# A change to a kernel

A Trainium2 kernel in raw Bass. Each change is traced through the code before it is run; then its result is given, and at the end why.

## The kernel

This version passes the check below. Parts that the changes do not touch are left out, as marked.

~~~python
import concourse.bass as bass
from concourse import mybir
from contextlib import ExitStack
class Chain:
    def __init__(self, engine, sem, base=0):
        self.engine, self.sem, self.base, self.n = engine, sem, base, 0
    def link(self, instruction):
        self.n += 1
        instruction.then_inc(self.sem, 1)
        self.engine.wait_ge(self.sem, self.base + self.n)
def reuse(engine, sem, n):
    if not (isinstance(n, int) and n == 0):
        engine.wait_ge(sem, n)
def at(k, each, offset):
    return k * each + offset
# ... lines 16 to 25 left out
def gnn_kernel(nc, x, src, dst, edge, W1, b1, g1, be1, W2, b2, g2, be2, W3, b3, eps1, out):
# ... lines 27 to 32 left out
    ds = bass.ds
    P = 128
    NODES, D = x.shape
    EDGES = edge.shape[0]
    EPS = 1e-5
    TG = 5
    EG = TG * P
    S = 5
    G = EDGES // EG
    SB = G // S
    WIN = 48
    NW = -(-NODES // WIN)
    HC = TG * D
    NP = 125
    NT = NODES // NP
    CT = 4
    CN = CT * NP
    PT = S * CT
    PIECES = NT // PT
    CHUNKS = NT // CT
    TABLE_POOL = 3 * NODES // 4
    BODY = 4 * S
    BODIES = G // BODY
# ... lines 56 to 61 left out
    x_v = x.rearrange("(p t) c -> p t c", p=NP)
# ... lines 63 to 65 left out
    counts_dram = nc.dram_tensor("counts_scratch", (NODES,), fp32, kind="Internal").ap()
    shares_dram = nc.dram_tensor("shares_scratch", (NODES,), fp32, kind="Internal").ap()
# ... lines 68 to 70 left out
    ctx = ExitStack()
    with ctx:
        def sb(where, name, shape, dt=fp32):
            return where.enter_context(nc.sbuf_tensor(name, shape, dt))
        in_use = []
        def sem(name):
            in_use.append(nc.alloc_semaphore(name))
            return in_use[-1]
        def sems(name):
            return [sem(f"{name}{s}") for s in range(S)]
# ... lines 81 to 84 left out
        steps = ctx.enter_context(nc.semaphore("steps"))
        def carry_wait(engine):
            engine.sem_inc(steps, 1)
        gathered_x = [ctx.enter_context(nc.semaphore(f"gathered_x{s}")) for s in range(2 * S)]
        gathered_x1 = [ctx.enter_context(nc.semaphore(f"gathered_x1{s}")) for s in range(2 * S)]
        gathered_general = ctx.enter_context(nc.semaphore("gathered_general"))
        table = sb(ctx, "table", [P, NODES + WIN])
        x_nodes = sb(ctx, "x_nodes", [NP, NT * D])
        src_idx = sb(ctx, "src_idx", [P, (SB + 1) * S * TG], int32)
        rel5 = sb(ctx, "rel5", [P, G, TG])
        base_all = sb(ctx, "base_all", [P, G])
        base_row = sb(ctx, "base_row", [1, SB, 8], int32)
        idx_ring = sb(ctx, "idx_ring", [P, S, TG], int32)
        ident = sb(ctx, "ident", [P, P])
        halves = sb(ctx, "halves", [P, P])
        window = sb(ctx, "window", [P, WIN])
        flag = sb(ctx, "flag", [1, 1], int32)
# ... lines 102 to 118 left out
        PS = ctx.enter_context(nc.psum_tensor("PS", [P, 8, 512], fp32))
        def banks(first, n, parts, cols):
            return PS[0:parts, first:first + n, :].rearrange("p b c -> p (b c)")[:, 0:cols]
        WORD = 4
        TABLE_AT = 16512
        table_bytes = table[0:D, 0:NODES].bitcast(mybir.dt.uint8)
        x3 = x_nodes[:, :].rearrange("p (t c) -> p t c", c=D)
        table_t = table[:, 0:NODES].rearrange("f (p t) -> f t p", t=NT)
        idx_flat = idx_ring[:, :, :].rearrange("p s j -> p (s j)")
        EVERY = S
        PERIODS = BODY // EVERY
        COPIED_SLOT = EVERY + 4
        BY_DVE, BY_ACT = 4, 3
        STEP = 32
# ... lines 133 to 140 stand in the diff
            return [dve.snap(reg, min_val=0, max_val=NODES - 1) for reg in pair_regs[two]]
# ... lines 142 to 164 left out
        s_x = sem("s_x")
# ... lines 166 to 169 left out
        with ExitStack() as here:
# ... lines 171 to 191 left out
                    def _(sp):
                        sp.dma_start(src_rows[:, :], src_v).then_inc(s_src, 16)
                        sp.dma_start(dst_rows[:, :], dst_v).then_inc(s_dst, 16)
                        sp.dma_start(base_in[:, :], first_v, allow_slow_non_contiguous=True).then_inc(s_first, 16)
                        sp.dma_start(x_nodes[:, :], x_v.rearrange("p t c -> p (t c)")).then_inc(s_x, 16)
                        sp.wait_ge(at_made, 2)
                        sp.dma_start(copied_at_dram, at_rows[:, :, :]).then_inc(copied_at_stored, 16)
# ... lines 199 to 225 left out
                    def _(pe):
                        pe.wait_ge(s_ident, 1)
                        for q in range(S):
                            pe.wait_ge(src_float, q + 1)
                            if q >= 2:
                                pe.wait_ge(pieces_taken, q - 1)
                            turn_indices(pe, q, q, index_tiles(src_rows), pieces_put)
# ... lines 233 to 254 left out
            Z = sb(here, "Z", [P, RING, TG, 2 * D])
# ... lines 256 to 260 left out
            off = sb(here, "off", [P, 1])
# ... lines 262 to 267 stand in the diff
            dst_taken = sem("dst_taken")
# ... lines 269 to 275 left out
            count_added = sem("count_added")
# ... lines 277 to 279 left out
            zt_taken = sem("zt_taken")
            dense_done = sem("dense_done")
# ... lines 282 to 291 left out
            with nc.Block() as block:
                @block.sync
                def _(sp):
                    def body(k, slots):
                        for s in range(slots):
                            if isinstance(k, int) and k == 0 and s == RING:
                                sp.wait_ge(copied_at_stored, 16)
                                for row in range(2):
                                    sp.dma_start(copied_at[row * PERIODS:(row + 1) * PERIODS, :, :],
                                                 copied_at_dram[1:, row, :].rearrange("(k t) p -> t k p", t=PERIODS)
                                                 ).then_inc(copied_at_loaded, 16)
# ... lines 303 to 309 stand in the diff
                        r = g % RING
                        if g >= RING:
# ... lines 312 to 322 stand in the diff
                    for q in range(S):
# ... lines 324 to 339 left out
                    def turn_rows(k, s):
# ... lines 341 to 351 stand in the diff
                        pe.wait_ge(zt_taken, at(k, BODY, s + 1))
                        if ab == 0:
# ... lines 354 to 357 left out
                        if alone:
                            nc.tensor.matmul(PS[D:P, bank, 0:HC], W1_sb[:, :], ZT[:, s % 2, HC:2 * HC],
# ... lines 360 to 377 stand in the diff
                    pe.wait_ge(var_in, 1)
# ... lines 379 to 381 left out
                def _(act):
# ... lines 383 to 386 left out
                    def body(k, slots):
                        for s in range(slots):
                            act.wait_ge(rows_done, at(k, BODY, s + 1))
                            wait_at(act, dense_done, k, BODY, s - 1)
# ... lines 391 to 396 stand in the diff
                    act.dma_start(h_dram[G - 1], h_ring[0:D, 2, :]).then_inc(h_stored[2], 16)
# ... lines 398 to 402 left out
                def _(dve):
# ... lines 404 to 435 left out
                    def one_hot(k, s):
                        wait_at(dve, dense_done, k, BODY, s + 1 - 10)
                        nc.vector.tensor_tensor(
                            hot[:, s // 2 % 5, s % 2, :, :], window[:, :].unsqueeze(1).to_broadcast([P, TG, WIN]),
                            rel5[:, ds(at(k, BODY, s), 1), :].rearrange("p g t -> p (g t)").unsqueeze(2)
# ... lines 441 to 448 stand in the diff
                        for c in range(2):
                            nc.vector.bn_stats(stats[:, ds(at(k, 120, 12 * q + 6 * c), 6)],
                                               PS[:, bank + c, 0:HC]).then_inc(stats_done, 1)
# ... lines 452 to 457 left out
                    def body(k, slots):
                        firsts = {}
                        for q in range(slots // 2):
                            for t in range(-(-2 * q // S), (2 * q + 1) // S + 1):
                                firsts[t] = load_pair_windows(dve, at(k, 4, t), t % 2)
                            one_hot(k, 2 * q + 2)
# ... lines 464 to 469 stand in the diff
                            dve.wait_ge(dense_done, G)
                            nc.vector.bn_stats(stats[:, 6 * (G - 1):6 * G], PS[:, bank, 0:HC]).then_inc(stats_done, 1)
                            count(k, 2 * q, firsts[0])
                            dve.wait_ge(h_stored[q % 5], 32 * k)
                            nc.vector.tensor_scalar(h_ring[0:D, q % 5, :].rearrange("p (c e) -> p c e", c=2),
                                                    PS[0:D, bank:bank + 2, 0:HC], b1c[0:D, :], None,
                                                    ALU.add).then_inc(h_ready, 1)
# ... lines 477 to 482 stand in the diff
                    dve.wait_ge(mean_put, 1)
# ... lines 484 to 496 left out
        def pass_b(here):
            hT = sb(here, "hT", [P, 5, EG])
            mT = sb(here, "mT", [P, 5, EG])
            msg = sb(here, "msg", [P, 5, TG, 2, D])
            hot = sb(here, "hot", [P, 5, 2, TG, WIN])
# ... lines 502 to 504 left out
            rows_dve = sem("rows_dve")
            rows_act = sem("rows_act")
# ... lines 507 to 518 stand in the diff
                        for q in range(slots // 2):
# ... lines 520 to 581 left out
                def _(dve):
# ... lines 583 to 601 left out
                    def body(k, slots):
# ... lines 603 to 610 left out
                        for q in range(slots // 2):
                            pair = (2 * (q - BEHIND), 2 * (q - BEHIND) + 1)
                            one_hot(k, q + 1, 1 if slots < BODY and q + 1 == slots // 2 else 2)
                            load_behind(pair)
# ... lines 615 to 642 stand in the diff
            silu_done = sem("gb_silu_done")
            turned = sem("gb_turned")
            msg_ready = sem("gb_msg_ready")
            hot_ready = sem("gb_hot_ready")
# ... lines 647 to 653 stand in the diff
                def _(sp):
                    with sp.If(sp.value_load(flag[0:1, 0:1], min_val=0, max_val=1) > 0):
                        with sp.Fori(0, G) as g:
                            sp.wait_ge(silu_done, g + 1)
                            sp.dma_start(h_slot[:, :], h_dram[g]).then_inc(h_in, 16)
                @block.scalar
                def _(act):
                    with act.If(act.value_load(flag[0:1, 0:1], min_val=0, max_val=1) > 0):
                        act.sem_inc(silu_done, 1)
                        with act.Fori(0, G) as g:
                            act.wait_ge(h_in, g * 16 + 16)
                            act.wait_ge(turned, g + 1)
                            act.activation(silu_slot[:, :], h_slot[:, :], ACT.Silu, bias=shift_col[0:D, :],
                                           scale=scale_col[0:D, :]).then_inc(silu_done, 1)
# ... lines 668 to 674 stand in the diff
                            pe.wait_ge(silu_done, g + 2)
# ... lines 676 to 682 left out
                            carry_wait(pe)
                            with pe.Fori(0, NW) as w:
# ... lines 685 to 704 stand in the diff
                            outside(dve, chain, cur, rel5[:, ds(g, 1), :].rearrange("p a t -> p (a t)"),
                                    base_all[:, ds(g, 1)], P)
                            carry_wait(dve)
                            with dve.Fori(0, NW) as w:
# ... lines 709 to 714 left out
                                dve.wait_ge(hot_ready, g * NW + w + 1)
                                nc.vector.tensor_scalar(cur[:, 0, :], cur[:, 0, :], -float(WIN), None,
# ... lines 717 to 724 stand in the diff
        def halves_of(put, i):
# ... lines 726 to 744 left out
        def shares_of(var, i):
            return var[:, i * PT:(i + 1) * PT].unsqueeze(2).to_broadcast(wide_z)
# ... lines 747 to 754 stand in the diff
            root = sb(here, "root_n", [D, 1])
            act_ring = sb(here, "act_ring", [D, S, CN])
# ... lines 757 to 773 stand in the diff
# ... lines 774 to 788 left out
# ... lines 789 to 809 stand in the diff
                        else:
                            sp.wait_ge(x1_by_dve, i + 1 - POOL_PIECES)
                        sp.dma_start(x1_v[:, i * PT * D:(i + 1) * PT * D],
                                     x_nodes[:, i * PT * D:(i + 1) * PT * D]).then_inc(x1_stored, 16)
# ... lines 814 to 825 stand in the diff
# ... lines 826 to 832 left out
                    for i in range(POOL_PIECES):
# ... lines 834 to 836 left out
                        nc.gpsimd.tensor_tensor(piece(i), piece(i), shares_of(var_z, i),
# ... lines 838 to 860 stand in the diff
                                pe.wait_ge(h2_ready, (i - 1) * S + s + 1)
                            nc.tensor.matmul(PS[0:D, s, 0:CN].rearrange("f (t p) -> f t p", t=CT),
                                             W2_sb[:, :], table_t[:, ds((i * S + s) * CT, CT), :],
                                             start=True, stop=True).then_inc(h2_put, 1)
# ... lines 865 to 868 left out
                    for i in range(PIECES):
                        if i >= 2:
                            pe.wait_ge(n_z_ready, i - 1)
                        for s in range(S):
                            pe.wait_ge(act_ready[s], i + 1)
                            for t in range(CT):
                                last = nc.tensor.transpose(halves_of(PS, i)[:, s * CT + t, :],
                                                           act_ring[:, s, t * NP:(t + 1) * NP], ident[0:D, 0:D])
# ... lines 877 to 892 stand in the diff
                            carry_wait(act)
                            act.activation(table_t[0:D, ds((i * S + s) * CT, CT), :],
                                           PS[0:D, s, 0:CN].rearrange("f (t p) -> f t p", t=CT),
                                           ACT.Identity, bias=b2c[:, :]).then_inc(h2_ready, 1)
# ... lines 897 to 919 left out
                    deviation(PIECES - 2, PIECES - 1)
# ... lines 921 to 931 stand in the diff
                        nc.vector.tensor_tensor(sums, sums, shares[D:P, n, :], ALU.mult).then_inc(means_done, 1)
                    def turn(i):
                        for s in range(S):
                            k = i * S + s
                            dve.wait_ge(h2_ready, k + 1)
                            nc.vector.bn_stats(stats[:, ds(k * 6, 6)], table_t[0:D, ds(k * CT, CT), :]
                                               ).then_inc(h2_stats, 1)
# ... lines 939 to 970 left out
        with ExitStack() as here:
# ... lines 972 to 975 left out
            SUMS = 4
# ... lines 977 to 980 left out
            dve_copied = sem("dve_copied")
            act_copied = sem("act_copied")
# ... lines 983 to 992 left out
            def by_engine(k, s):
# ... lines 994 to 1011 stand in the diff
                return table_t[0:D, c * CT:(c + 1) * CT, :].rearrange("f (u a) p -> f u a p", a=2)[:, :, odd, :]
            with nc.Block() as block:
                @block.sync
                def _(sp):
                    def load(k, s):
                        wait_at(sp, sum_put, k, BODY, s + 1 - RING)
                        sp.dma_start(E[:, s % RING, :, :], edge_v[at(k, BODY, s)]).then_inc(e_loaded[s % RING], 16)
                    def body(k, slots):
                        for s in range(slots):
                            load(k, s)
                    all_bodies(sp, body)
# ... lines 1023 to 1089 left out
                def _(act):
                    def body(k, slots):
                        for s in range(slots):
                            act.wait_ge(sum_put, at(k, BODY, s + 1))
                            wait_at(act, summed, k, BODY, s + 1 - RING)
# ... lines 1095 to 1103 stand in the diff
                    act.wait_ge(x1T_odd, CHUNKS)
                    act.wait_ge(x1T_even, CHUNKS)
# ... lines 1106 to 1108 left out
                def _(dve):
# ... lines 1110 to 1120 left out
                    def body(k, slots):
                        for s in range(slots):
                            if s % S == 0:
                                load_windows(dve, at(k, 4, s // S))
                                firsts = windows_of_turn(dve)
                            if not (slots < BODY and s + AHEAD >= slots):
# ... lines 1127 to 1135 stand in the diff
                    nc.vector.tensor_scalar(W3T[0:D, :], W3T[0:D, :], eps1c[0:D, :], None, ALU.mult)
# ... lines 1137 to 1160 left out
                def _(sp):
                    with sp.If(sp.value_load(flag[0:1, 0:1], min_val=0, max_val=1) > 0):
                        with sp.Fori(0, G) as g:
                            sp.wait_ge(msg_ready, g + 1)
                            sp.dma_start(E[:, :, :], edge_v[g]).then_inc(e_in, 16)
# ... lines 1166 to 1177 left out
                def _(act):
                    with act.If(act.value_load(flag[0:1, 0:1], min_val=0, max_val=1) > 0):
                        act.sem_inc(msg_ready, 1)
                        with act.Fori(0, G) as g:
                            act.wait_ge(sum_in, g + 1)
                            act.wait_ge(added, g * NW + 1)
                            act.activation(msg[:, :, :], E[:, :, :], ACT.Relu).then_inc(msg_ready, 1)
# ... lines 1185 to 1246 left out
                def _(sp):
                    for i in range(PIECES):
                        sp.wait_ge(y_ready, i + 1)
                        sp.dma_start(out_v[:, i * PT * D:(i + 1) * PT * D],
                                     x_nodes[:, i * PT * D:(i + 1) * PT * D]).then_inc(y_stored, 16)
                    sp.wait_ge(y_stored, 16 * PIECES)
                @block.tensor
                def _(pe):
                    for i in range(PIECES):
                        if i >= 2:
                            pe.wait_ge(biased, i - 1)
                        for t in range(PT):
                            last = nc.tensor.matmul(halves_of(PS, i)[:, t, :], table_t[:, i * PT + t, :], W3T[:, :],
                                                    start=True, stop=True)
                        last.then_inc(lin_put, 1)
# ... lines 1262 to 1321 left out
~~~

## The check

Each version is built for the chip and then run in the instruction-level simulator with its race detector on. The run must end, and the outputs must be finite and agree with the reference within bounds. A version can fail by a data race, a semaphore race, a deadlock, NaN or inf, wrong values, a read of memory that it has not written, or a refusal by the build. The simulator fills memory that was never written with NaN and refuses most reads of bytes that still belong to an earlier tile.

## Change 1, to the kernel above

~~~diff
--- before.py
+++ after.py
@@ -133,8 +133,33 @@
         copied_at = sb(ctx, "copied_at", [2 * PERIODS, BODIES, P], int32)
         copied_at_stored = ctx.enter_context(nc.semaphore("copied_at_stored"))
         copied_at_loaded = ctx.enter_context(nc.semaphore("copied_at_loaded"))
+        counts_out = ctx.enter_context(nc.semaphore("counts_out"))
+        shares_out = ctx.enter_context(nc.semaphore("shares_out"))
         copied_at_dram = nc.dram_tensor("copied_at_scratch", (SB, 2, P), int32, kind="Internal").ap()
         COPIED = [g for g in range(COPIED_SLOT, G, EVERY)]
+        def copy_rows(engine, kind, row, k, T, step, copy, to, copied):
+            row = PERIODS * row + T
+            _, columns = nc.values_load_multi_w_load_instructions(
+                copied_at[row:row + 1, ds(at(k, 1, 0), 1), step * STEP:(step + 1) * STEP].rearrange("o a n -> o (a n)"),
+                [kind], min_val=TABLE_AT, max_val=TABLE_AT + WORD * (NODES - 1),
+                skip_runtime_bounds_check_because="src holds numbers of nodes")
+            for n, column in enumerate(columns):
+                last = copy(to[:, T % 2, step * STEP + n:step * STEP + n + 1].bitcast(mybir.dt.uint8),
+                            table_bytes[:, ds(column - TABLE_AT, WORD)])
+            if step == P // STEP - 1:
+                last.then_inc(copied, 1)
+        def by_act(to, of):
+            return nc.scalar.activation(to, of, ACT.Copy)
+        def by_dve(to, of):
+            return nc.vector.tensor_copy(to, of)
+        def outside(dve, chain, cur, rel, base, parts):
+            one = cur[:, 1, :]
+            chain.link(nc.vector.tensor_scalar(cur[:, 0, :], rel, 0.0, None, ALU.is_lt))
+            chain.link(nc.vector.tensor_scalar(one, rel, float(WIN - 1), None, ALU.is_gt))
+            chain.link(nc.vector.tensor_tensor(cur[:, 0, :], cur[:, 0, :], one, ALU.add))
+            chain.link(nc.vector.tensor_scalar(one, rel, base, 1.0, ALU.add, ALU.add))
+            chain.link(nc.vector.tensor_tensor(cur[:, 0, :], cur[:, 0, :], one, ALU.mult))
+            chain.link(nc.vector.tensor_scalar(cur[:, 0, :], cur[:, 0, :], -1.0, None, ALU.add))
         window_regs = [nc.vector.alloc_register(f"window_reg{s}") for s in range(S)]
         pair_regs = [[nc.vector.alloc_register(f"window_reg_{two}_{s}") for s in range(S)] for two in range(2)]
         def pair_windows(dve, two):
@@ -262,6 +287,39 @@
             var = sb(here, "var", [P, 1])
             ones_bf = sb(here, "ones_bf", [P, D], bf16)
             hot = sb(here, "hot_a", [P, 5, 2, TG, WIN], bf16)
+            rows_dve = sb(here, "a_rows_by_dve", [D, 2, P])
+            rows_act = sb(here, "a_rows_by_act", [D, 2, P])
+            hot_out = sb(here, "hot_outside", [P, TG, WIN], bf16)
+            cur_out = sb(here, "cur_outside", [P, 2, TG])
+            A_COPIED_SLOT = BODY + 4
+            TURN_FROM = 2
+            dve_copied = sem("a_dve_copied")
+            act_copied = sem("a_act_copied")
+            x_put = sem("a_x_put")
+            x_ready = sem("a_x_ready")
+            sums_zeroed = sem("sums_zeroed")
+            counts_done = sem("counts_done")
+            ga_hot_ready = sem("ga_hot_ready")
+            ga_summed = sem("ga_summed")
+            ga_added = sem("ga_added")
+            ga_moved_on = sem("ga_moved_on")
+            ga_chain = sem("ga_chain")
+            def by_engine(k, s):
+                return s % EVERY == COPIED_SLOT % EVERY and not (isinstance(k, int) and k * BODY + s < A_COPIED_SLOT)
+            def copied_count(k, s):
+                return at(k, PERIODS, (s - COPIED_SLOT % EVERY) // EVERY - (PERIODS - 1))
+            def chunks_of(k, s):
+                if not (isinstance(k, int) and k == 0):
+                    return ()
+                return [c for c in (2 * (s - TURN_FROM), 2 * (s - TURN_FROM) + 1) if 0 <= c < CHUNKS]
+            def x_bank(c):
+                return 2 * ((TURN_FROM + c // 2) % 2) + c % 2
+            def xT_put(c, odd):
+                return PS[odd * D:(odd + 1) * D, x_bank(c), 0:2 * NP].rearrange("f (u p) -> f u p", p=NP)
+            def xT_rows(c, odd):
+                return table_t[0:D, c * CT:(c + 1) * CT, :].rearrange("f (u a) p -> f u a p", a=2)[:, :, odd, :]
+            def copies_in_turn(k, s):
+                return EVERY * (PERIODS - 1) <= s if isinstance(k, int) and k == 0 else k is not BODIES
             dst_float = sem("dst_float")
             first_float = sem("first_float")
             dst_put = sem("dst_put")
@@ -303,7 +361,9 @@
                             wait_at(sp, rows_done, k, BODY, s + 1 - RING)
                             sp.dma_start(Z[:, s % RING, :, D:2 * D], edge_v[at(k, BODY, s)]).then_inc(e_loaded[s % RING], 16)
                     all_bodies(sp, body)
-                    sp.wait_ge(s_x, 16)
+                    sp.wait_ge(counts_done, 1)
+                    sp.dma_start(counts_dram.rearrange("(o n) -> o n", o=1), table[D:D + 1, 0:NODES]).then_inc(counts_out, 16)
+                    sp.wait_ge(sums_zeroed, 1)
                 @block.gpsimd
                 def _(pool):
                     for g in range(G):
@@ -312,11 +372,15 @@
                             pool.wait_ge(rows_done, g + 1 - RING)
                             carry_wait(pool)
                         for j in range(TG):
+                            if g >= A_COPIED_SLOT and g in COPIED and j in (BY_DVE, BY_ACT):
+                                continue
                             n = g * TG + j
                             nc.gpsimd.indirect_dma_start(
                                 out=Z[:, r, j, 0:D], out_offset=None, in_=x,
                                 in_offset=bass.IndirectOffsetOnAxis(ap=src_idx[:, n:n + 1], axis=0)
                             ).then_inc(gathered[r], 16)
+                    pool.wait_ge(counts_out, 16)
+                    nc.gpsimd.memset(table[D:P, :], 0.0).then_inc(sums_zeroed, 1)
                 @block.tensor
                 def _(pe):
                     pe.wait_ge(dst_float, 1)
@@ -341,11 +405,39 @@
                         r = s % RING
                         wait_at(pe, zt_taken, k, BODY, s - 1)
                         pe.wait_ge(e_loaded[r], at(k, 32, 16 * (s // RING) + 16))
-                        pe.wait_ge(gathered[r], at(k, 32 * TG, 16 * TG * (s // RING) + 16 * TG))
+                        put = banks(2 * (s % 2), 2, P, EG)
+                        for c in chunks_of(k, s - 2):
+                            pe.wait_ge(x_ready, 2 * (c + 1))
+                        own = (BY_DVE, BY_ACT) if by_engine(k, s) else ()
+                        for j, copied, rows in ((BY_DVE, dve_copied, rows_dve), (BY_ACT, act_copied, rows_act)):
+                            if j in own:
+                                pe.wait_ge(copied, copied_count(k, s))
+                                nc.tensor.matmul(put[D:P, j * P:(j + 1) * P], Z[:, r, j, D:2 * D], ident[:, :],
+                                                 start=True, stop=True)
+                                nc.tensor.matmul(put[0:D, j * P:(j + 1) * P], ident[0:D, 0:D],
+                                                 rows[:, s // EVERY % 2 ^ 1, :], start=True, stop=True)
+                        pe.wait_ge(gathered[r], gathered_by(k, s))
                         for j in range(TG):
-                            last = nc.tensor.transpose(banks(2 * (s % 2), 2, P, EG)[:, j * P:(j + 1) * P],
-                                                       Z[:, r, j, :], ident[:, :])
+                            if j not in own:
+                                last = nc.tensor.transpose(put[:, j * P:(j + 1) * P], Z[:, r, j, :], ident[:, :])
                         last.then_inc(rows_done, 1)
+                    def gathered_by(k, s):
+                        if s % EVERY != COPIED_SLOT % EVERY:
+                            return at(k, 32 * TG, 16 * TG * (s // RING) + 16 * TG)
+                        if isinstance(k, int):
+                            g = k * BODY + s
+                            return sum(48 if c >= A_COPIED_SLOT else 16 * TG for c in range(g % RING, g + 1, RING))
+                        return at(k, 2 * 48, 48 * (s // RING + 1) + 2 * (16 * TG - 48))
+                    def turn_x(k, s):
+                        if chunks_of(k, s):
+                            pe.wait_ge(s_x, 16)
+                            pe.wait_ge(zt_taken, s + 1)
+                        for c in chunks_of(k, s):
+                            for u in range(2):
+                                last = nc.tensor.transpose(PS[:, x_bank(c), u * NP:(u + 1) * NP],
+                                                           x_nodes[:, (4 * c + 2 * u) * D:(4 * c + 2 * u + 2) * D],
+                                                           ident[0:NP, 0:NP])
+                            last.then_inc(x_put, 1)
                     def dense(k, s, alone):
                         q, ab = s // 2, s % 2
                         bank = 4 + 2 * (q % 2)
@@ -360,18 +452,31 @@
                                              start=True, stop=True)
                         pe.wait_ge(hot_ready, at(k, BODY, s + 1))
                         for j in range(TG):
-                            last = nc.tensor.matmul(PS[0:D, bank + ab, HC:HC + WIN], ones_bf[:, :],
+                            last = nc.tensor.matmul(PS[D:P, bank + ab, HC:HC + WIN], ones_bf[:, :],
                                                     hot[:, q % 5, ab, j, :], start=(j == 0), stop=(j == TG - 1))
                         last.then_inc(dense_done, 1)
                     def body(k, slots):
                         for s in range(slots):
                             if not (slots < BODY and s == slots - 1):
                                 turn_rows(k, s + 1)
+                            turn_x(k, s)
                             dense(k, s, slots < BODY and s == slots - 1)
                     turn_rows(0, 0)
                     all_bodies(pe, body)
                     pe.wait_ge(count_added, G)
                     pe.wait_ge(h_ready, PAIRS + 1)
+                    with pe.If(pe.value_load(flag[0:1, 0:1], min_val=0, max_val=1) > 0):
+                        pe.sem_inc(ga_summed, 1)
+                        with pe.Fori(0, G) as g:
+                            pe.wait_ge(ga_moved_on, g * NW + 1)
+                            carry_wait(pe)
+                            with pe.Fori(0, NW) as w:
+                                pe.wait_ge(ga_hot_ready, g * NW + w + 1)
+                                pe.wait_ge(ga_added, g * NW + w + 1)
+                                for j in range(TG):
+                                    last = nc.tensor.matmul(PS[D:P, 1, 0:WIN], ones_bf[:, :], hot_out[:, j, :],
+                                                            start=(j == 0), stop=(j == TG - 1))
+                                last.then_inc(ga_summed, 1)
                     pe.wait_ge(mean_in, 1)
                     nc.tensor.matmul(PS[:, 6, 0:1], halves[:, :], moments[:, 0:1], start=True,
                                      stop=True).then_inc(mean_put, 1)
@@ -391,6 +496,16 @@
                             act.activation(ZT[:, s % 2, :], banks(2 * (s % 2), 2, P, EG), ACT.Copy).then_inc(zt_taken, 1)
                             if s % 2 == 1 and not (isinstance(k, int) and k == 0 and s == 1):
                                 store(k, s // 2 - 1)
+                            for c in chunks_of(k, s):
+                                act.wait_ge(x_put, c + 1)
+                                for odd in range(2):
+                                    act.activation(xT_rows(c, odd), xT_put(c, odd), ACT.Copy).then_inc(x_ready, 1)
+                            if slots == BODY and s % EVERY < P // STEP and copies_in_turn(k, s):
+                                if isinstance(k, int) and s == EVERY * (PERIODS - 1):
+                                    act.wait_ge(x_ready, 2 * CHUNKS)
+                                    act.wait_ge(copied_at_loaded, 32)
+                                copy_rows(act, mybir.EngineType.Activation, 1, k, s // EVERY, s % EVERY, by_act, rows_act,
+                                          act_copied)
                     all_bodies(act, body)
                     store(BODIES, 1)
                     act.wait_ge(h_ready, PAIRS + 1)
@@ -441,8 +556,19 @@
                             .to_broadcast([P, TG, WIN]), ALU.is_equal).then_inc(hot_ready, 1)
                     def count(k, s, firsts):
                         wait_at(dve, count_added, k, BODY, s)
-                        nc.vector.tensor_tensor(table[0:D, ds(firsts[s % S], WIN)], table[0:D, ds(firsts[s % S], WIN)],
-                                                PS[0:D, 4 + s % 4, HC:HC + WIN], ALU.add).then_inc(count_added, 1)
+                        nc.vector.tensor_tensor(table[D:P, ds(firsts[s % S], WIN)], table[D:P, ds(firsts[s % S], WIN)],
+                                                PS[D:P, 4 + s % 4, HC:HC + WIN], ALU.add).then_inc(count_added, 1)
+                    def copy_steps(k, q):
+                        steps = P // STEP * PERIODS
+                        for n in range(q * steps * 2 // BODY, (q + 1) * steps * 2 // BODY):
+                            T, step = n // (P // STEP), n % (P // STEP)
+                            if isinstance(k, int):
+                                if T < PERIODS - 1:
+                                    continue
+                                if step == 0:
+                                    dve.wait_ge(x_ready, 2 * CHUNKS)
+                                    dve.wait_ge(copied_at_loaded, 32)
+                            copy_rows(dve, mybir.EngineType.DVE, 0, k, T, step, by_dve, rows_dve, dve_copied)
                     def pair(k, q, firsts):
                         bank = 4 + 2 * (q % 2)
                         dve.wait_ge(dense_done, at(k, BODY, 2 * q + 2))
@@ -464,6 +590,8 @@
                             pair(k, q, firsts)
                             if 2 * q + 3 < slots or slots == BODY:
                                 one_hot(k, 2 * q + 3)
+                            if slots == BODY:
+                                copy_steps(k, q)
                         if slots < BODY:
                             q = slots // 2
                             bank = 4 + 2 * (q % 2)
@@ -477,6 +605,32 @@
                     one_hot(0, 0)
                     one_hot(0, 1)
                     all_bodies(dve, body)
+                    dve.wait_ge(count_added, G)
+                    with dve.If(dve.value_load(flag[0:1, 0:1], min_val=0, max_val=1) > 0):
+                        dve.sem_inc(ga_added, 1)
+                        dve.sem_inc(ga_moved_on, 1)
+                        with dve.Fori(0, G) as g:
+                            chain = Chain(dve, ga_chain, g * 6)
+                            dve.wait_ge(ga_moved_on, g * NW + 1)
+                            outside(dve, chain, cur_out, rel5[:, ds(g, 1), :].rearrange("p a t -> p (a t)"),
+                                    base_all[:, ds(g, 1)], P)
+                            carry_wait(dve)
+                            with dve.Fori(0, NW) as w:
+                                dve.wait_ge(ga_summed, g * NW + w + 1)
+                                dve.wait_ge(ga_moved_on, g * NW + w + 1)
+                                nc.vector.tensor_tensor(
+                                    hot_out[:, :, :], window[:, :].unsqueeze(1).to_broadcast([P, TG, WIN]),
+                                    cur_out[:, 0, :].unsqueeze(2).to_broadcast([P, TG, WIN]),
+                                    ALU.is_equal).then_inc(ga_hot_ready, 1)
+                                dve.wait_ge(ga_hot_ready, g * NW + w + 1)
+                                nc.vector.tensor_scalar(cur_out[:, 0, :], cur_out[:, 0, :], -float(WIN), None,
+                                                        ALU.add).then_inc(ga_moved_on, 1)
+                                dve.wait_ge(ga_summed, g * NW + w + 2)
+                                dve.wait_ge(ga_added, g * NW + w + 1)
+                                nc.vector.tensor_tensor(table[D:P, ds(w * WIN, WIN)], table[D:P, ds(w * WIN, WIN)],
+                                                        PS[D:P, 1, 0:WIN], ALU.add).then_inc(ga_added, 1)
+                        dve.wait_ge(ga_added, G * NW + 1)
+                    dve.sem_inc(counts_done, 1)
                     chain = Chain(dve, a_chain)
                     dve.wait_ge(stats_done, G)
                     nc.vector.bn_aggr(moments[:, :], stats[:, :]).then_inc(mean_in, 1)
@@ -507,12 +661,22 @@
             hot_ready = sem("hot_ready")
             summed = sem("summed")
             added = sem("added")
+            counts = sb(here, "counts", [NP, NT])
+            counts_in = sem("counts_in")
+            shares_made = sem("shares_made")
+            count_chain = sem("count_chain")
             DVE_TILES = 2
             BEHIND = 2
             def turned_rows(q, by_act):
                 bank, tiles = 2 * (q % 2) + by_act, TG - DVE_TILES if by_act else DVE_TILES
                 return PS[:, bank, 0:tiles * P].rearrange("p (j a c) -> p j a c", j=tiles, a=2)
             with nc.Block() as block:
+                @block.gpsimd
+                def _(pool):
+                    pool.dma_start(counts[:, :], counts_dram.rearrange("(p t) -> p t", p=NP)).then_inc(counts_in, 16)
+                    pool.wait_ge(shares_made, 1)
+                    pool.dma_start(shares_dram.rearrange("(p t) -> p t", p=NP), counts[:, :]).then_inc(shares_out, 16)
+                    pool.wait_ge(shares_out, 16)
                 @block.sync
                 def _(sp):
                     def body(k, slots):
@@ -615,28 +779,27 @@
                             add_behind(pair[0])
                             take(k, q, 2)
                             add_behind(pair[1])
+                            if isinstance(k, int) and k == 0 and q == 5:
+                                make_shares()
                         if slots < BODY:
                             last = range(2 * (slots // 2 - BEHIND), slots)
                             take(k, slots // 2, 1)
                             load_behind(last)
                             for s in last:
                                 add_behind(s)
+                    def make_shares():
+                        chain = Chain(dve, count_chain)
+                        dve.wait_ge(counts_in, 16)
+                        chain.link(nc.vector.tensor_scalar(counts[:, :], counts[:, :], 1.0, None, ALU.max))
+                        nc.vector.reciprocal(counts[:, :], counts[:, :]).then_inc(shares_made, 1)
                     one_hot(0, 0, 2)
                     all_bodies(dve, body)
         with ExitStack() as here:
             pass_b(here)
-        def outside(dve, chain, cur, rel, base, parts):
-            one = cur[:, 1, :]
-            chain.link(nc.vector.tensor_scalar(cur[:, 0, :], rel, 0.0, None, ALU.is_lt))
-            chain.link(nc.vector.tensor_scalar(one, rel, float(WIN - 1), None, ALU.is_gt))
-            chain.link(nc.vector.tensor_tensor(cur[:, 0, :], cur[:, 0, :], one, ALU.add))
-            chain.link(nc.vector.tensor_scalar(one, rel, base, 1.0, ALU.add, ALU.add))
-            chain.link(nc.vector.tensor_tensor(cur[:, 0, :], cur[:, 0, :], one, ALU.mult))
-            chain.link(nc.vector.tensor_scalar(cur[:, 0, :], cur[:, 0, :], -1.0, None, ALU.add))
         with ExitStack() as here:
             h_slot = sb(here, "h_slot", [D, EG])
             silu_slot = sb(here, "silu_slot", [D, EG])
-            msg = sb(here, "msg_g", [P, TG, 2 * D])
+            msg = sb(here, "msg_g", [P, TG, D])
             hot = sb(here, "hot_g", [P, TG, WIN])
             cur = sb(here, "cur_g", [P, 2, TG])
             h_in = sem("gb_h_in")
@@ -647,7 +810,6 @@
             summed = sem("gb_summed")
             added = sem("gb_added")
             moved_on = sem("gb_moved_on")
-            ones_set = sem("gb_ones_set")
             gb_chain = sem("gb_chain")
             with nc.Block() as block:
                 @block.sync
@@ -668,7 +830,6 @@
                 @block.tensor
                 def _(pe):
                     with pe.If(pe.value_load(flag[0:1, 0:1], min_val=0, max_val=1) > 0):
-                        pe.wait_ge(ones_set, 1)
                         pe.sem_inc(turned, 1)
                         pe.sem_inc(summed, 1)
                         with pe.Fori(0, G) as g:
@@ -685,20 +846,19 @@
                                 pe.wait_ge(hot_ready, g * NW + w + 1)
                                 pe.wait_ge(added, g * NW + w + 1)
                                 for j in range(TG):
-                                    last = nc.tensor.matmul(PS[:, 1, 0:WIN], msg[:, j, :], hot[:, j, :],
+                                    last = nc.tensor.matmul(PS[D:P, 1, 0:WIN], msg[:, j, :], hot[:, j, :],
                                                             start=(j == 0), stop=(j == TG - 1))
                                 last.then_inc(summed, 1)
                 @block.vector
                 def _(dve):
                     with dve.If(dve.value_load(flag[0:1, 0:1], min_val=0, max_val=1) > 0):
-                        nc.vector.memset(msg[:, :, 0:D], 1.0).then_inc(ones_set, 1)
                         dve.sem_inc(added, 1)
                         dve.sem_inc(moved_on, 1)
                         dve.sem_inc(msg_ready, 1)
                         with dve.Fori(0, G) as g:
                             chain = Chain(dve, gb_chain, g * 6)
                             dve.wait_ge(turned, g + 2)
-                            nc.vector.tensor_copy(msg[:, :, D:2 * D],
+                            nc.vector.tensor_copy(msg[:, :, :],
                                                   PS[:, 2, 0:HC].rearrange("p (t c) -> p t c", c=D)
                                                   ).then_inc(msg_ready, 1)
                             dve.wait_ge(moved_on, g * NW + 1)
@@ -717,8 +877,8 @@
                                                         ALU.add).then_inc(moved_on, 1)
                                 dve.wait_ge(summed, g * NW + w + 2)
                                 dve.wait_ge(added, g * NW + w + 1)
-                                nc.vector.tensor_tensor(table[:, ds(w * WIN, WIN)], table[:, ds(w * WIN, WIN)],
-                                                        PS[:, 1, 0:WIN], ALU.add).then_inc(added, 1)
+                                nc.vector.tensor_tensor(table[D:P, ds(w * WIN, WIN)], table[D:P, ds(w * WIN, WIN)],
+                                                        PS[D:P, 1, 0:WIN], ALU.add).then_inc(added, 1)
         wide_z = [NP, PT, D]
         def piece(i):
             return x3[:, i * PT:(i + 1) * PT, :]
@@ -747,8 +907,6 @@
         clear_semaphores()
         with ExitStack() as here:
             QUARTER = NODES // 4
-            x_ring = sb(here, "x_ring", [NP, S, CT, D])
-            counts = sb(here, "counts", [NP, NT])
             shares = sb(here, "shares", [P, 4, QUARTER])
             stats = sb(here, "stats_n", [D, CHUNKS * 6])
             moments = sb(here, "moments_n", [D, 2])
@@ -757,17 +915,9 @@
             square = sb(here, "square_n", [NP, 2, PT, D])
             mean_z = sb(here, "mean_z_n", [NP, PT])
             var_z = sb(here, "var_z_n", [NP, NT])
-            x_loaded = sems("x_loaded")
-            x_turned = sems("x_turned")
-            counts_out = sem("counts_out")
-            counts_in = sem("counts_in")
-            shares_made = sem("shares_made")
-            shares_out = sem("shares_out")
             shares_in = [sem(f"shares_in{n}") for n in range(4)]
             means_done = sem("means_done")
             last_mean_done = sem("last_mean_done")
-            count_chain = sem("count_chain")
-            xT_ready = sems("xT_ready")
             h2_put = sem("h2_put")
             h2_ready = sem("h2_ready")
             h2_stats = sem("h2_stats")
@@ -789,21 +939,9 @@
             x1_by_dve = sem("x1_by_dve")
             x1_stored = sem("x1_stored")
             POOL_PIECES = 2
-            def x_rows(i, s, odd):
-                return table_t[0:D, ds((i * S + s) * CT, CT), :].rearrange("f (u a) p -> f u a p", a=2)[:, :, odd, :]
-            def x_put(s, odd):
-                return PS[odd * D:(odd + 1) * D, s, 0:2 * NP].rearrange("f (u p) -> f u p", p=NP)
             with nc.Block() as block:
                 @block.sync
                 def _(sp):
-                    def turn(i):
-                        for s in range(S):
-                            reuse(sp, x_turned[s], i)
-                            sp.dma_start(x_ring[:, s, :, :], x_v[:, ds((i * S + s) * CT, CT), :]
-                                         ).then_inc(x_loaded[s], 16)
-                    turn(0)
-                    with sp.Fori(1, PIECES) as i:
-                        turn(i)
                     for i in range(PIECES):
                         if i < POOL_PIECES:
                             sp.wait_ge(x1_by_pool, i + 1)
@@ -814,12 +952,6 @@
                     sp.wait_ge(x1_stored, 16 * PIECES)
                 @block.gpsimd
                 def _(pool):
-                    pool.dma_start(counts_dram.rearrange("(o n) -> o n", o=1), table[0:1, 0:NODES]).then_inc(counts_out, 16)
-                    pool.wait_ge(counts_out, 16)
-                    pool.dma_start(counts[:, :], counts_dram.rearrange("(p t) -> p t", p=NP)).then_inc(counts_in, 16)
-                    pool.wait_ge(shares_made, 1)
-                    pool.dma_start(shares_dram.rearrange("(p t) -> p t", p=NP), counts[:, :]).then_inc(shares_out, 16)
-                    pool.wait_ge(shares_out, 16)
                     for n in (3, 0, 1, 2):
                         pool.dma_start(shares[D:P, n, :],
                                        shares_dram[n * QUARTER:(n + 1) * QUARTER].partition_broadcast(D)
@@ -838,23 +970,8 @@
                                                 ALU.mult).then_inc(x1_by_pool, 1)
                 @block.tensor
                 def _(pe):
-                    def turn(i):
-                        for s in range(S):
-                            pe.wait_ge(x_loaded[s], i * 16 + 16)
-                            reuse(pe, xT_ready[s], i * 2)
-                            carry_wait(pe)
-                            for u in range(2):
-                                last = nc.tensor.transpose(PS[:, s, u * NP:(u + 1) * NP],
-                                                           x_ring[:, s, 2 * u:2 * u + 2, :].rearrange("p t c -> p (t c)"),
-                                                           ident[0:NP, 0:NP])
-                            last.then_inc(x_turned[s], 1)
-                    turn(0)
-                    with pe.Fori(1, PIECES) as i:
-                        turn(i)
                     pe.wait_ge(means_done, 3)
                     pe.wait_ge(last_mean_done, 1)
-                    for s in range(S):
-                        pe.wait_ge(xT_ready[s], 2 * PIECES)
                     def turn(i):
                         for s in range(S):
                             if not isinstance(i, int):
@@ -877,16 +994,6 @@
                             last.then_inc(act_turned[s], 1)
                 @block.scalar
                 def _(act):
-                    act.wait_ge(counts_out, 16)
-                    def turn(i):
-                        for s in range(S):
-                            act.wait_ge(x_turned[s], i + 1)
-                            carry_wait(act)
-                            for odd in range(2):
-                                act.activation(x_rows(i, s, odd), x_put(s, odd), ACT.Copy).then_inc(xT_ready[s], 1)
-                    turn(0)
-                    with act.Fori(1, PIECES) as i:
-                        turn(i)
                     def turn(i):
                         for s in range(S):
                             act.wait_ge(h2_put, i * S + s + 1)
@@ -921,11 +1028,7 @@
                     deviation(PIECES - 1, PIECES)
                 @block.vector
                 def _(dve):
-                    chain = Chain(dve, count_chain)
                     nc.vector.tensor_scalar(eps1c[:, :], eps_c[:, :], 1.0, None, ALU.add)
-                    dve.wait_ge(counts_in, 16)
-                    chain.link(nc.vector.tensor_scalar(counts[:, :], counts[:, :], 1.0, None, ALU.max))
-                    nc.vector.reciprocal(counts[:, :], counts[:, :]).then_inc(shares_made, 1)
                     for n in range(3):
                         sums = table[D:P, n * QUARTER:(n + 1) * QUARTER]
                         dve.wait_ge(shares_in[n], 16)
@@ -994,18 +1097,6 @@
                 return s % EVERY == COPIED_SLOT % EVERY and not (isinstance(k, int) and k * BODY + s < COPIED_SLOT)
             def copied_count(k, s):
                 return at(k, PERIODS, (s - COPIED_SLOT % EVERY) // EVERY)
-            def copy_rows(engine, kind, row, k, s, copy, to, copied):
-                T = s // EVERY
-                step = s % EVERY
-                row = PERIODS * row + T
-                _, nodes = nc.values_load_multi_w_load_instructions(
-                    copied_at[row:row + 1, ds(at(k, 1, 0), 1), step * STEP:(step + 1) * STEP].rearrange("o a n -> o (a n)"),
-                    [kind], min_val=TABLE_AT, max_val=TABLE_AT + WORD * (NODES - 1), skip_runtime_bounds_check_because="src holds numbers of nodes")
-                for n, node in enumerate(nodes):
-                    last = copy(to[:, T % 2, step * STEP + n:step * STEP + n + 1].bitcast(mybir.dt.uint8),
-                                table_bytes[:, ds(node - TABLE_AT, WORD)])
-                if step == P // STEP - 1:
-                    last.then_inc(copied, 1)
             def x1_put(c, odd):
                 return PS[odd * D:(odd + 1) * D, c % S, 0:2 * NP].rearrange("f (u p) -> f u p", p=NP)
             def x1_rows(c, odd):
@@ -1095,9 +1186,8 @@
                             act.activation(msg[:, s % RING, :, :].rearrange("p t c -> p (t c)"), PS[:, s % SUMS, 0:HC],
                                            ACT.Relu).then_inc(msg_ready, 1)
                             if slots == BODY and s % EVERY < P // STEP:
-                                copy_rows(act, mybir.EngineType.Activation, 1, k, s, by_act, rows_act, act_copied)
-                    def by_act(to, of):
-                        return act.activation(to, of, ACT.Copy)
+                                copy_rows(act, mybir.EngineType.Activation, 1, k, s // EVERY, s % EVERY, by_act, rows_act,
+                                          act_copied)
                     for c in range(CHUNKS):
                         act.wait_ge(x1_turned, c + 1)
                         act.activation(x1_rows(c, 0), x1_put(c, 0), ACT.Copy).then_inc(x1T_even, 1)
@@ -1127,9 +1217,7 @@
                                 one_hot(k, s + AHEAD)
                             add(k, s, firsts[s % S])
                             if slots == BODY and s % EVERY < P // STEP:
-                                copy_rows(dve, mybir.EngineType.DVE, 0, k, s, by_dve, rows_dve, dve_copied)
-                    def by_dve(to, of):
-                        return nc.vector.tensor_copy(to, of)
+                                copy_rows(dve, mybir.EngineType.DVE, 0, k, s // EVERY, s % EVERY, by_dve, rows_dve, dve_copied)
                     for c in range(CHUNKS):
                         dve.wait_ge(x1_turned, c + 1)
                         nc.vector.tensor_copy(x1_rows(c, 1), x1_put(c, 1)).then_inc(x1T_odd, 1)
~~~

### Trace

1. Hunks in order.
- Setup: semaphores `counts_out`, `shares_out`; `copy_rows`, `by_act`, `by_dve`, `outside` hoisted.
- Pass A names: `rows_dve`, `rows_act` [64,2,128], `hot_out`, `cur_out`, eleven semaphores, index helpers.
- SP: waits `counts_done`, stores table row D to DRAM, waits `sums_zeroed`. Pool: skips tiles 3 and 4 of copied groups, then zeroes `table[D:P]`.
- PE: identity matmuls for the copied tiles, `gathered_by`, `turn_x` in banks 0-3, counts moved to PS[D:P], an If branch.
- ACT and DVE: x transposes into `table[0:D]`, column copies, counts at D:P, general count branch.
- Pass B: `counts`, shares made by Pool and DVE. General B: `msg` narrowed, output only D:P.
- Node pass: x loading, turning and count work removed. Pass C: shared `copy_rows`.

2. Sizes. BODY=20, EVERY=5, PERIODS=4. `h_ring[0:D, 2, :]` for group G-1 and the single odd slot fit G=625, BODIES=31, five remaining slots. `gathered_by` adding 32*TG per body fits RING=10. NODES is not printed. With 10000 nodes, NT=80, CHUNKS=20 and PIECES=4, and the x chunks use s=2..11. The same range would hold up to 36 chunks.

3. Do the gather counts match? Pool skips two of five gathers when g>=24 and g is in 9,14,...,624. At k=1, s=4, g=24, r=4: 80+80+48=208; the formula gives 96+48+64=208. At s=9, r=9: 80+80+48=208, and the formula is again 208. At s=14: 256 on both sides. The last, g=624, takes the integer sum: 160+61*48=3088. `turn_rows(k, 20)` has s%5=0 and uses the old form on r=0, which is never skipped. The counts agree.

4. Do copy counts and buffers match? Copied index 3 is g=24, held at (k=0, T=3), buffer 1. PE reads `s // EVERY % 2 ^ 1`, which is 1 at s=4, and waits 4+0-3=1. For g=29, (k=1, T=0), buffer 0 and count 2 match. For g=124 the wait is 24-3=21; copies made are 1+5*4=21. ACT makes T=3 of body 0 at s=15..18. DVE's n ranges are q=8: 12,13 and q=9: 14,15. Each set increments once, at step 3.

5. Can a copy overwrite rows that PE still reads? ACT T=1 at k=1 starts at s=5, after `rows_done` >= 26, so g=24 is read. DVE T=1 starts at q=3 (n=4), after `dense_done` >= 20k+8, while the former reader is g=20k+4. T=0 follows g=20k-1, T=2 starts at q=5 after g=20k+9, and T=3 starts at q=8 after g=20k+14. All are ordered. Can PE wait forever? T=2 ends at q=7, which needs `dense_done` 20k+16; PE wants it before dense slot 20k+18. No cycle there.

6. The x transposes share banks with ZT input. `x_bank(c)` for c=2(s-2) is 2*(s%2), for the next c one more. PE first waits `zt_taken` s+1, so ACT has finished those banks. `turn_rows(s+2)` waits `x_ready` 2*(c+1) for both chunks before writing them again. ACT waits `x_put` c+1. At s=2: PE turns rows 3, waits `zt_taken` 3, puts chunks 0 and 1; ACT gives `zt_taken` 3 before waiting for them. No circular wait appears. DVE's reads in the bodies stay in banks 4-7.

7. Is x present and in the right order? `pe.wait_ge(s_x, 16)` replaces SP's wait. A [125,128] piece becomes [128,125]; even tiles land in 0:D, odd in D:P, and `xT_rows` picks a=odd. Column p*NT+t is the node number, so a byte offset of 4*node is right. DVE and ACT both wait `x_ready` 2*CHUNKS and `copied_at_loaded` 32 before the first copy, including ACT for its own writes.

8. Copied tile matmuls: Z[:, r, j, D:2D] against ident gives [64,128] at D:P; ident[0:D,0:D] against rows gives [64,128] at 0:D. They follow `e_loaded` and the copied wait. The last transpose comes later and carries `rows_done`; the Trainium skill's TensorE page states matmuls complete in program order. The ungathered half of Z is never read for these tiles.

9. Counts at PS[D:P, bank+ab, 320:368]. The second slot's h matmul at D:P clears written bits in the first count's bank. Does it damage the first count? The group has already ended, and the Trainium skill's PSUM page says `first_mm` clears bits, not data; columns 0:320 are disjoint. Reuse waits at `ab == 0` are left out; the banks themselves are unchanged. DVE's add takes one PSUM input and starts at partition 64 throughout.

10. Counts leave: DVE waits `count_added` G (or `ga_added` G*NW+1 in the branch), so its sequencer increment of `counts_done` follows completed adds. SP stores, Pool waits `counts_out` 16, zeroes D:P, and SP waits `sums_zeroed`. Copies read only 0:D, so the memset does not meet them. The initial zeroing of D:P is left out; pass B's sums needed it already.

11. General branch, first trip: initial increments of 1 on `ga_summed`, `ga_added`, `ga_moved_on` meet waits g*NW+w+1; the chain base g*6 fits six links. PE enters after `h_ready` PAIRS+1, so bank 1 is free. Where `flag` is written is left out; if it were written only at DVE's end, the branch would read too early. Nothing printed shows that.

12. Pass B: `make_shares` runs at k=0, q=5, is defined before `all_bodies`, waits `counts_in`, chains max to reciprocal. Pool waits `shares_made`, then `shares_out` 16. Whether pass B had another Pool section is unseen.

13. Node pass removals: waits on `x_loaded`, `xT_ready`, `counts_out` and `counts_in` go with their producers. W2 matmuls still wait `means_done` and `last_mean_done`; rows 0:D date from pass A. ACT writes 0:D only after `h2_put`. General B no longer adds to 0:D, which would have spoiled x.

14. Space grows by about 2.6 KB in pass A and about 320 B in pass B. Register pressure on DVE rises in pass A: window values next to 32 columns, as in pass C. The Trainium skill does not give a register limit.

15. No fault was followed to a failure. The riskiest new access is `turn_x` in the banks of the row transposes, closed by `pe.wait_ge(zt_taken, s + 1)` and `pe.wait_ge(x_ready, 2 * (c + 1))`. What remains is the unseen flag write and registers. A pass is forecast.

Verdict before the run: it passes the check (chance of passing: 77 in 100).

### Result

The version passed the check. It also gave the right result on a Trainium2 chip.

## Why change 1 passed

A near version failed with a data race:

~~~text
PsumBankConflict: PSUM bank conflict (core 0): Activation READ(PS) and the earlier PE WRITE(PS) both use PSUM bank 1, partitions 0-31, and nothing orders them: the earlier instruction is PE instruction #90 and engine Activation is only synchronized with PE instructions through #76.
Prior Instruction I-10373 :  PE Matmult out=[dt.float32@PS_set+765:[[4096, 128], [1, 125]]] in=[dt.float32@ident_set:[[128, 125], [1, 125]], dt.float32@x_nodes_set+128:[[6400, 125], [1, 128]]] start_tensor_calc=True stop_tensor_calc=True is_transpose=True tile_size=(128, 128) tile_position=(0, 0)  update:S[a_x_put]++1
[cut]
~~~

From that version to this one:

~~~diff
--- before.py
+++ after.py
@@ -313,6 +313,8 @@
                     return ()
                 return [c for c in (2 * (s - TURN_FROM), 2 * (s - TURN_FROM) + 1) if 0 <= c < CHUNKS]
+            def x_bank(c):
+                return 2 * ((TURN_FROM + c // 2) % 2) + c % 2
             def xT_put(c, odd):
-                return PS[odd * D:(odd + 1) * D, 1 + 2 * (c % 2), P:P + 2 * NP].rearrange("f (u p) -> f u p", p=NP)
+                return PS[odd * D:(odd + 1) * D, x_bank(c), 0:2 * NP].rearrange("f (u p) -> f u p", p=NP)
             def xT_rows(c, odd):
                 return table_t[0:D, c * CT:(c + 1) * CT, :].rearrange("f (u a) p -> f u a p", a=2)[:, :, odd, :]
@@ -405,4 +407,6 @@
                         pe.wait_ge(e_loaded[r], at(k, 32, 16 * (s // RING) + 16))
                         put = banks(2 * (s % 2), 2, P, EG)
+                        for c in chunks_of(k, s - 2):
+                            pe.wait_ge(x_ready, 2 * (c + 1))
                         own = (BY_DVE, BY_ACT) if by_engine(k, s) else ()
                         for j, copied, rows in ((BY_DVE, dve_copied, rows_dve), (BY_ACT, act_copied, rows_act)):
@@ -426,11 +430,10 @@
                         return at(k, 2 * 48, 48 * (s // RING + 1) + 2 * (16 * TG - 48))
                     def turn_x(k, s):
+                        if chunks_of(k, s):
+                            pe.wait_ge(s_x, 16)
+                            pe.wait_ge(zt_taken, s + 1)
                         for c in chunks_of(k, s):
-                            if c >= 2:
-                                pe.wait_ge(x_ready, 2 * (c - 1))
-                            else:
-                                pe.wait_ge(s_x, 16)
                             for u in range(2):
-                                last = nc.tensor.transpose(PS[:, 1 + 2 * (c % 2), P + u * NP:P + (u + 1) * NP],
+                                last = nc.tensor.transpose(PS[:, x_bank(c), u * NP:(u + 1) * NP],
                                                            x_nodes[:, (4 * c + 2 * u) * D:(4 * c + 2 * u + 2) * D],
                                                            ident[0:NP, 0:NP])
~~~

The weakest place is the x transposes, which borrow banks 0-3 from the row transposes.

The near version wrote chunk c into bank `1 + 2 * (c % 2)` from column `P`. Its message names output offset 765 = 512 + 128 + 125 and input `x_nodes_set+128`, which is chunk 0, u=1, in bank 1. The ACT read is likely slot 2's copy of `banks(0, 2, P, EG)`. That copy uses only columns 0-127 of bank 1, disjoint from the x columns. It waits for `rows_done` 3, while PE issues chunk 0 after `turn_rows(3)`, so nothing orders the pair. The deciding rule, from the message and the Trainium skill's PSUM page, goes by bank and 32-partition quadrant, whatever the columns.

In this version `x_bank(c)` gives banks 2*(s%2) and 2*(s%2)+1 in slot s. `pe.wait_ge(zt_taken, s + 1)` holds the transposes until ACT has copied slot s out of those banks. `pe.wait_ge(x_ready, 2 * (c + 1))`, over `chunks_of(k, s - 2)`, holds the next row transposes there until ACT has read both x chunks. Slot s+1's rows use the other two banks.

The trace in hindsight. The forecast was right. Step 6 decided it, naming both waits that the near version lacked.

Step 2, "With 10000 nodes, NT=80, CHUNKS=20 and PIECES=4", was a guess: the near message's row pitch of 6400 over D=64 gives NT=100, 12500 nodes, 25 chunks, five pieces and slots 2-14. Step 2, "would hold up to 36 chunks", is false: ACT waits for all chunks in slot 15, after that slot's own chunks, so 28 is the most.

Step 14, "about 320 B", should be 400 B.

The initial zeroing in step 10 and the flag write in step 11 rested on left-out lines. The pass settles the register and space doubts for the build and leaves no flag failure on this input.

To carry over. When PE work borrows PSUM banks that another engine drains in turn, check by bank and quadrant, not by column, that a wait orders the earlier drain before the new write and the new read before the next owner's write.
